# A change to a kernel

A Trainium2 kernel in raw Bass. Each change is traced through the code before it is run; then its result is given, and at the end why.

## The inputs

The reference program's inputs, by name, type and shape:

~~~text
x: float32 [3125, 128]
src: int32 [103125]
dst: int32 [103125]
edge_attr_32: float32 [103125, 32]
edge_attr_64: float32 [103125, 64]
edge_weight: float32 [103125]
L0_gnn_weight: float32 [128, 128]
L0_gnn_bias: float32 [128]
L1_gnn_rad_w0: float32 [64, 256]
L1_gnn_rad_b0: float32 [256]
L1_gnn_rad_w1: float32 [256, 128]
L1_gnn_rad_b1: float32 [128]
L1_gnn_sph_w0: float32 [32, 256]
L1_gnn_sph_b0: float32 [256]
L1_gnn_sph_w1: float32 [256, 128]
L1_gnn_sph_b1: float32 [128]
L1_gnn_wq: float32 [128, 128]
L1_gnn_wk: float32 [128, 128]
L1_gnn_wv: float32 [128, 128]
~~~

## The kernel

This version passes the check below. Parts that the changes do not touch are left out, as marked.

~~~python
from contextlib import ExitStack
import concourse.bass as bass
from concourse import mybir
P = 128
WIN = 42
PARTS = 3
DIGITS = 64
TILES = 4
GE = P * TILES
HEADS, HD = 8, 16
RAD, SPH, HID = 64, 32, 256
EPS = 1e-5
# ... lines 13 to 69 left out
def run_steps(eng, total, step, p=0, unroll=UNROLL, last=LAST):
    turns = (total - FIRST - last) // unroll
    assert FIRST + turns * unroll + last == total and turns > 0
    for c in range(FIRST):
        step(Step(c, p=p, total=total))
    with eng.Fori(0, turns) as i:
        for j in range(unroll):
            step(Step(FIRST + j, unroll, i, p, total))
    for c in range(total - last, total):
        step(Step(c, p=p, total=total))
# ... lines 80 to 83 left out
def build(nc, x, x_pad, src_idx, src_e, dst_e, dst_row, dst_first, cut_e, rad_t, sph_t, w_l0, b_l0, rad_w0, rad_b0,
# ... lines 85 to 102 left out
    assert (DEG_STEPS - FIRST - LAST) % UNROLL == 0
    CHUNKS = -(-NB // CHUNK)
    XS_DVE = 0, NB * 3 // 10, NB * 6 // 10
    XS_ACT = NB * 6 // 10, NB * 8 // 10, NB
    HI = NP // DIGITS
    with ExitStack() as ctx:
# ... lines 109 to 167 left out
        w0_raw = sb("w0_raw", [P, 2, HID])
        w0_hi = sb("w0_hi", [P, 2, HID], F32R)
        w0_lo = sb("w0_lo", [P, 2, HID], F32R)
# ... lines 171 to 238 left out
        s_whi = sem("s_whi")
# ... lines 240 to 242 left out
        s_pre = sem("s_pre")
        s_set = sem("s_set")
# ... lines 245 to 324 left out
        def passes(eng, sweep):
            return eng.value_load(passes_i[0:1, sweep - 1:sweep], min_val=1, max_val=(WINDOWS1, WINDOWS2)[sweep - 1])
        def steps1(eng, step, p):
            run_steps(eng, UNITS, step, p, UNROLL1, LAST1)
        def steps2(eng, step, p):
            run_steps(eng, UNITS, step, p, UNROLL2, LAST2)
# ... lines 331 to 337 left out
        def _(sp):
# ... lines 339 to 345 left out
            sp.wait_ge(s_pre, PRE.passes)
            n_pass1, n_pass2 = passes(sp, 1), passes(sp, 2)
            def load_features(m, mlp, group):
# ... lines 349 to 352 left out
                for j in range(2):
                    sp.dma_start(xraw[j * SPH:(j + 1) * SPH, k, 1, :], sph_t[:, ds(edge, GE)]).then_inc(mlp.s_x[k], 16)
# ... lines 355 to 376 left out
            with sp.Fori(0, n_pass1) as p:
# ... lines 378 to 385 left out
            def load_rows(pair):
                a, h = pair.slot(2), slice(2 * pair.slot(2), 2 * pair.slot(2) + 2)
# ... lines 388 to 418 left out
            for c in range(CHUNKS):
                n, rows = len(blocks(c)), slice(blocks(c)[0] * P, (blocks(c)[-1] + 1) * P)
# ... lines 421 to 423 left out
            for c in range(CHUNKS):
                n, rows = len(blocks(c)), slice(blocks(c)[0] * P, (blocks(c)[-1] + 1) * P)
# ... lines 426 to 456 left out
            with sp.Fori(0, n_pass2) as p:
# ... lines 458 to 461 left out
                sp.sem_inc(s_sp_pass, 1)
                first_loads(p + 1)
            for c in range(CHUNKS):
                sp.wait_ge(s_fnorm, blocks(c)[-1] + 1)
                full = [b for b in blocks(c) if (b + 1) * P <= N]
                if full:
                    sp.dma_start(out[full[0] * P:(full[-1] + 1) * P, :].rearrange("(b p) f -> p b f", p=P),
                                 nodes[:, full[0]:full[-1] + 1, :]).then_inc(s_out, 16)
            if N % P:
                sp.dma_start(out[N // P * P:N, :], nodes[0:N % P, N // P, :]).then_inc(s_out, 16)
            sp.wait_ge(s_out, 16 * (-(-(N // P) // CHUNK) + (1 if N % P else 0)))
        @block.gpsimd
        def _(pool):
            pool.iota(check[:, 0:KEYS], [[1, KEYS]], base=0, channel_multiplier=0,
                      allow_small_or_imprecise_dtypes=True).then_inc(s_const, 1)
            pool.wait_ge(s_const, 1)
            pool.tensor_copy(iota_key[:, :], check[:, 0:KEYS]).then_inc(s_const, 1)
            pool.memset(dig[:, :, COLS:DEG_STEPS * DEG_COLS, :], 255.0).then_inc(s_const, 1)
            pool.iota(iota_win[:, :], [[1, WIN]], base=0, channel_multiplier=0,
                      allow_small_or_imprecise_dtypes=True).then_inc(s_const, 1)
            pool.iota(iota_row[:, :, :], [[PARTS, WIN], [0, PARTS]], base=0, channel_multiplier=0,
                      allow_small_or_imprecise_dtypes=True).then_inc(s_const, 1)
            pool.memset(ones[:, :], 1.0).then_inc(s_const, 1)
            pool.memset(ident[:, :], 0.0).then_inc(s_const, 1)
            pool.wait_ge(s_const, 7)
            pool.affine_select(out=ident[:, :], in_=ident[:, :], compare_op=ALU.not_equal, fill=1.0, base=0,
                               pattern=[[-1, P]], channel_multiplier=1).then_inc(s_const, 1)
            pool.memset(acc[:, :], 0.0).then_inc(s_fill, 1)
            pool.memset(count[:, :], 0.0).then_inc(s_fill, 1)
            done = [0]
            def step(ins):
                done[0] += 1
                ins.then_inc(s_set, 1)
                return done[0]
            def step_wait(v):
                pool.wait_ge(s_set, v)
            pool.wait_ge(s_cast, CAST.dst)
            v = step(pool.tensor_tensor(rel[:, :].rearrange("p (g t) -> p g t", t=2 * TILES),
                                        dst_f[:, :].rearrange("p (g t) -> p g t", t=2 * TILES),
                                        base_f[:, :].unsqueeze(2).to_broadcast([P, PAIRS, 2 * TILES]), ALU.subtract))
            pool.wait_ge(s_cast, CAST.tile)
            step(pool.tensor_tensor(near[:, :], dst_f[:, COLS1:COLS], tile_f[:, :], ALU.subtract))
            whole = (DENSE - LEN1) // LEN
            rest = LEN1 + whole * LEN
            def spans(t):
                return t[:, LEN1:rest].rearrange("p (k t) -> p k t", t=LEN)
            step(pool.tensor_tensor(coff[:, 0:LEN1], tile_f[:, 0:LEN1], tile_f[:, 0:1].to_broadcast([P, LEN1]),
                                    ALU.subtract))
            step(pool.tensor_tensor(spans(coff), spans(tile_f), spans(tile_f)[:, :, 0:1].to_broadcast([P, whole, LEN]),
                                    ALU.subtract))
            v = step(pool.tensor_tensor(coff[:, rest:DENSE], tile_f[:, rest:DENSE],
                                        tile_f[:, rest:rest + 1].to_broadcast([P, DENSE - rest]), ALU.subtract))
            assert 2 + whole == SPANS
            step_wait(v)
            step(pool.tensor_copy(check[:, 0:COLS], rel[:, :]))
            step(pool.tensor_scalar(check[:, COLS:COLS + DENSE], near[:, :], (WIN - 0.4) / NARROW, None, ALU.mult))
            v = step(pool.tensor_scalar(check[:, COLS + DENSE:COLS + 2 * DENSE], coff[:, :],
                                        (WIN - 0.4) / (WIDE - NARROW + 1), None, ALU.mult))
            assert v == SET.rel, v
# ... lines 521 to 529 stand in the diff
                pool.sem_inc(s_go, 1)
                for t in range(TILES):
                    pool.indirect_dma_start(gath[:, k, t * width:(t + 1) * width], None, table,
                                            bass.IndirectOffsetOnAxis(ap=idx[:, pair.slot(4), j * TILES + t:j * TILES + t + 1], axis=0)
                                            ).then_inc(s_gath[k], 16)
            def sweep1(s):
                pool.wait_ge(s_idx1[s.slot(4)], s.round(4) * 16 + 16)
                for j in range(2):
                    if not s.before(2):
                        pool.wait_ge(s_sum1, (s - 2).tick + 1)
                    gather(s, j, s_idx1, s_gath1, gath1, xs_d, D)
            def sweep2(s):
                for pair in pairs2(s):
                    pool.wait_ge(s_idx2[pair.slot(4)], pair.round(4) * 16 + 16)
                    for j in range(2):
                        group = pair.sub(2, j, G)
                        if not group.before(RING2):
                            pool.wait_ge(s_msg, (group - RING2).tick + 1)
                        gather(pair, j, s_idx2, s_gath2, gath2, kv_d, 2 * D)
            def start_over(s_gath, groups, s_again):
                k = len(s_gath)
                pool.sem_inc(s_go, 1)
                pool.inc_swdge_sem(s_gath, [16 * TILES * ((groups + k - 1 - j) // k) for j in range(k)], mode="sub")
                pool.sem_inc(s_again, 1)
            with pool.Fori(0, n_pass1) as p:
                steps1(pool, sweep1, p)
                pool.wait_ge(s_acc1, p * UNITS + UNITS)
                start_over(s_gath1, 2 * UNITS, s_again[0])
            for c in range(CHUNKS):
# ... lines 559 to 564 stand in the diff
                pool.wait_ge(s_kvt[j], 16 * chunks_in(j, 4))
            with pool.Fori(0, n_pass2) as p:
                steps2(pool, sweep2, p)
                pool.wait_ge(s_acc2, p * PAIRS + PAIRS)
                start_over(s_gath2, G, s_again[1])
        @block.scalar
        def _(act):
            for j in range(2):
                act.dma_start(w0_raw[j * RAD:(j + 1) * RAD, 0, :], rad_w0).then_inc(s_wts, 16)
            for j in range(4):
                act.dma_start(w0_raw[j * SPH:(j + 1) * SPH, 1, :], sph_w0).then_inc(s_wts, 16)
            for j, b in enumerate((rad_b1, sph_b1)):
                act.dma_start(b1_rows[j:j + 1, :], b.rearrange("(o f) -> o f", o=1)).then_inc(s_wts, 16)
            for j, b in enumerate((rad_b0, sph_b0)):
                act.dma_start(b0[:, 2 * j:2 * j + 2], b.rearrange("(c p) -> p c", p=P),
                              allow_slow_non_contiguous=True).then_inc(s_wts, 16)
            for j, w in enumerate((rad_w1, sph_w1)):
                act.dma_start(w1[:, 2 * j:2 * j + 2, :], w.rearrange("(c p) f -> p c f", p=P)).then_inc(s_wts, 16)
            act.dma_start(w_l0_sb[:, :], w_l0).then_inc(s_wts, 16)
            act.dma_start(b_l0_sb[:, :], b_l0.partition_broadcast(P)).then_inc(s_wts, 16)
            for j, w in enumerate((wq, wk, wv)):
                act.dma_start(wqkv[:, j * D:(j + 1) * D], w).then_inc(s_wts, 16)
            act.dma_start(nodes[:, :, :], x_pad).then_inc(s_wts, 16)
            act.dma_start(cut[:, :], cut_e).then_inc(s_wts, 16)
            act.wait_ge(s_dst, 32)
            act.activation(base_f[:, :], base_bi[:, :], ACT.Copy).then_inc(s_cast, 1)
            act.activation(dst_f[:, :], dst_ei[:, :], ACT.Copy).then_inc(s_cast, 1)
            act.wait_ge(s_tile, 32)
            act.activation(tile_f[:, :], tile_i[:, :], ACT.Copy).then_inc(s_cast, 1)
            act.activation(relrow0[:, :, :], dst_rowi[:, :, :], ACT.Copy).then_inc(s_cast, 1)
            act.wait_ge(s_wts, WEIGHTS)
            act.activation(w0_hi[:, :, :], w0_raw[:, :, :], ACT.Copy).then_inc(s_whi, 1)
            act.activation(wqkv[:, 0:D], wqkv[:, 0:D], ACT.Copy, scale=1.0 / (HD ** 0.5 * AVG_NEIGHBORS)).then_inc(s_whi, 1)
            act.wait_ge(s_pre, PRE.deg)
            act.activation(dinv[:, :], dinv[:, :], ACT.Sqrt).then_inc(s_degp, 1)
            act.wait_ge(s_pre, PRE.dinv)
            for b in range(XS_ACT[0], NB):
                act.activation(xs_sb[:, b, :], nodes[:, b, :], ACT.Copy, scale=dinv[:, b:b + 1]).then_inc(s_xsa, 1)
            xs_rows = xs_d.rearrange("(b p) f -> p b f", p=P)
            for j in range(2):
                act.wait_ge(s_pre, PRE.xs + j)
                act.dma_start(xs_rows[:, XS_DVE[j]:XS_DVE[j + 1], :],
                              xs_sb[:, XS_DVE[j]:XS_DVE[j + 1], :]).then_inc(s_xs, 16)
                act.wait_ge(s_xsa, XS_ACT[j + 1] - XS_ACT[0])
                act.dma_start(xs_rows[:, XS_ACT[j]:XS_ACT[j + 1], :],
                              xs_sb[:, XS_ACT[j]:XS_ACT[j + 1], :]).then_inc(s_xs, 16)
            act.activation(low_f[:, :], half_i[:, 0, :], ACT.Copy).then_inc(s_cast, 1)
# ... lines 612 to 618 stand in the diff
            def seed_bias(w_ps, mlp):
                act.activation(w_ps.rearrange("p (t f) -> p t f", t=TILES),
                               b1_full[:, :].unsqueeze(1).to_broadcast([P, TILES, D]), ACT.Copy).then_inc(mlp.s_seed, 1)
            def split_hi(s, mlp):
                k = s.slot(mlp.ring)
                act.wait_ge(mlp.s_x[k], (s.round(mlp.ring) + 1) * 48)
                if not s.before(2):
                    act.wait_ge(mlp.s_l1, ((s - 2).tick + 1) * 4)
                act.activation(xsplit[0:RAD, s.slot(2), :, :], xraw[:, k, :, :], ACT.Copy).then_inc(mlp.s_hi, 1)
            def silu(s, mlp):
                hid_ps = hid1_ps if mlp is mlp1 else hid2_ps
                for c in range(4):
                    act.wait_ge(mlp.s_l1, s.tick * 4 + c + 1)
                    if c == 0 and not s.before(2):
                        act.wait_ge(mlp.s_w, (s - 2).tick + 1)
                    act.activation(hid[:, s.slot(2), c, :], hid_ps[s.sub(4, c, 4 * s.total).slot(len(hid_ps))][:, :], ACT.Silu,
                                   bias=b0[:, c:c + 1]).then_inc(mlp.s_silu, 1)
            def activate(s, mlp):
                if s.before(1):
                    split_hi(s, mlp)
                    split_hi(s + 1, mlp)
                    silu(s, mlp)
                if not s.is_last(2):
                    split_hi(s + 2, mlp)
                if not s.is_last():
                    silu(s + 1, mlp)
            def sweep1(s):
                activate(s, mlp1)
                act.wait_ge(mlp1.s_w, s.tick + 1)
                if not s.before(2):
                    act.wait_ge(s_wstore[s.slot(2)], ((s - 2).round(2) + 1) * 16)
                act.activation(w_sb[:, s.slot(2), :], w1_ps[0][:, :], ACT.Copy).then_inc(s_wcopy, 1)
                if not s.is_last():
                    act.wait_ge(s_wcopy, s.tick + 1)
                    seed_bias(w1_ps[0][:, :], mlp1)
                if s.c % SPAN == SPAN - 1:
                    clear_counts(s.span(SPANS) - 1)
                if s.is_last():
                    clear_counts(s.span(SPANS))
            def clear_counts(k):
                act.wait_ge(s_span, k.tick + 1)
                own = counts[:, k.slot(2), :, :]
                act.activation(own, own, ACT.Copy, scale=0.0).then_inc(s_zero, 1)
            with act.Fori(0, n_pass1) as p:
                steps1(act, sweep1, p)
                for j in range(2):
                    act.wait_ge(s_wstore[j], (p + 1) * 16 * ((UNITS + 1 - j) // 2))
                act.wait_ge(s_acc1, p * UNITS + UNITS)
            def root(c, s_var, s_std):
                act.wait_ge(s_var, c + 1)
                r = rstd[:, blocks(c)[0]:blocks(c)[-1] + 1]
                act.activation(r, r, ACT.Sqrt).then_inc(s_std, 1)
            def scaled(c, s_shift, s_norm):
                act.wait_ge(s_shift, c + 1)
                for b in blocks(c):
                    act.activation(nodes[:, b, :], nodes[:, b, :], ACT.Identity, bias=shift[:, b:b + 1],
                                   scale=rstd[:, b:b + 1]).then_inc(s_norm, 1)
            def copy_transposes(c):
                act.wait_ge(s_tr, c + 1)
                cols = slice(0, len(blocks(c)) * P)
                own = slice(blocks(c)[0] * P, (blocks(c)[-1] + 1) * P)
                act.activation(x_t[:, own], bank[2 + c % 2][:, cols], ACT.Copy).then_inc(s_trc, 1)
            def q_hi(c):
                cols = slice(0, len(blocks(c)) * D)
                act.wait_ge(s_projq, c + 1)
                if c >= 4:
                    act.wait_ge(s_qt[c % 4], 48 * (c // 4) + (48 if c % 4 == 1 else 0))
                act.activation(q_parts[:, c % 4, 0, cols], bank[4 + c % 2][:, cols], ACT.Copy).then_inc(s_hi, 1)
            def q_mid(c):
                cols = slice(0, len(blocks(c)) * D)
                act.wait_ge(s_rest, c + 1)
                act.activation(q_parts[:, c % 4, 1, cols], q_rest[:, c % 2, cols], ACT.Copy).then_inc(s_mid, 1)
            def copy_kv(c):
                if c >= 4:
                    act.wait_ge(s_kvt[c % 4], c // 4 * 16)
                for b in blocks(c)[::2]:
                    n = min(2, NB - b)
                    act.wait_ge(s_proj, b + n)
                    act.activation(kv_out[:, c % 4, b % CHUNK:b % CHUNK + n, :].rearrange("p b f -> p (b f)"),
                                   bank[6 + b // 2 % 2][:, 0:n * 2 * D], ACT.Copy).then_inc(s_projc, 1)
            root(0, s_var, s_std)
            root(1, s_var, s_std)
            scaled(0, s_shift, s_norm)
            for c in range(CHUNKS + 1):
                if c < CHUNKS:
                    copy_transposes(c)
                if c + 1 < CHUNKS:
                    scaled(c + 1, s_shift, s_norm)
                if c >= 1:
                    copy_kv(c - 1)
                if c + 2 < CHUNKS:
                    root(c + 2, s_var, s_std)
            for c in range(CHUNKS + 1):
                if c < CHUNKS:
                    q_hi(c)
                if c >= 1:
                    q_mid(c - 1)
            def sweep2(s):
                first = s.sub(4, 0, G)
                for j, m in enumerate(mlps2(s)):
                    activate(m, mlp2)
                    if not m.before(1) and not m.is_last():
# ... lines 721 to 726 stand in the diff
            root(0, s_fvar, s_fstd)
            root(1, s_fvar, s_fstd)
            for c in range(CHUNKS):
                scaled(c, s_fshift, s_fnorm)
                if c + 2 < CHUNKS:
                    root(c + 2, s_fvar, s_fstd)
        @block.tensor
        def _(pe):
            b1_wide = b1_rows[:, :].unsqueeze(1).to_broadcast([2, TILES, D])
            def count_src(s):
                b = s.slot(4)
                pe.wait_ge(s_hot, s.n + 1)
                for t in range(DEG_COLS):
                    half = t % 2 * DIGITS
                    mm = pe.matmul(bank[1][half:half + DIGITS, 0:HI], lo_hot[:, b, t, :], hi_hot[:, b, t, :],
                                   start=(isinstance(s.n, int) and s.n == 0 and t < 2),
                                   stop=(isinstance(s.n, int) and s.n == DEG_STEPS - 1 and t >= DEG_COLS - 2),
                                   skip_group_check=True)
                mm.then_inc(s_degmm, 1)
            run_steps(pe, DEG_STEPS, count_src)
            pe.wait_ge(s_wts, WEIGHTS)
            pe.wait_ge(s_const, 8)
            pe.matmul(bank[4][:, :], ones[0:2, :], b1_wide, start=True, stop=True).then_inc(s_bias, 1)
            pe.wait_ge(s_pre, PRE.viol)
            pe.matmul(bank[0][:, 0:1], ones[:, :], small[:, 2:3], start=True, stop=True).then_inc(s_viol, 1)
# ... lines 752 to 758 stand in the diff
                k = len(hid_ps)
                if 0 in chunks:
                    pe.wait_ge(mlp.s_lo, s.tick + 1)
                for c in chunks:
                    if not s.before(1) or c >= k:
                        pe.wait_ge(mlp.s_silu, s.tick * 4 + c + 1 - k)
                    to = hid_ps[s.sub(4, c, 4 * s.total).slot(k)][:, :]
                    m, cols = c // 2, slice((c % 2) * P, (c % 2) * P + P)
                    mm = pe.matmul(to, w0_hi[:, m, cols], xsplit[:, b, m, :], start=True, stop=(m == 1))
                    if m == 0:
                        mm = pe.matmul(to, w0_lo[:, m, cols], xsplit[:, b, m, :], start=False, stop=True)
                    mm.then_inc(mlp.s_l1, 1)
            def layer2(s, mlp, w_ps, chunks=range(4)):
                b = s.slot(2)
                seeded = 1 if mlp is mlp1 else 2
                if 0 in chunks:
                    if s.before(seeded):
                        pe.matmul(w_ps[:, :], ones[0:2, :], b1_wide, start=True, stop=False, skip_group_check=True)
                    else:
                        earlier = Step(s.c - seeded, s.unroll, s.i, s.p, s.total - seeded)
                        pe.wait_ge(mlp.s_seed, earlier.tick + 1)
                for c in chunks:
                    pe.wait_ge(mlp.s_silu, s.tick * 4 + c + 1)
                    for t in range(TILES):
                        mm = pe.matmul(w_ps[:, t * D:(t + 1) * D], hid[:, b, c, t * P:(t + 1) * P], w1[:, c, :],
                                       start=False, stop=(c == 3), skip_group_check=True)
                if 3 in chunks:
                    mm.then_inc(mlp.s_w, 1)
            def add_tile(rows, b, k):
                first = k if k + 2 < 2 * TILES else k - 2
                at = 2 * WIN - (k - first) * WIN
                return pe.matmul(bank[7][:, at:at + 3 * WIN], rows,
                                 onehot[:, b, first:first + 3, :].rearrange("p t n -> p (t n)"), start=(k == 0),
                                 stop=(k == 2 * TILES - 1), skip_group_check=True)
            def sum1(s):
                b = s.slot(2)
                pe.wait_ge(s_hot1, s.tick + 1)
                if not s.before(1):
                    pe.wait_ge(s_acc1, s.tick)
                if s.c % SPAN == SPAN - 1:
                    pe.wait_ge(s_wide, (s.span(SPANS) - 1).tick + 1)
                if s.is_last():
                    pe.wait_ge(s_wide, s.span(SPANS).tick + 1)
                for j in range(2):
                    k = 2 * b + j
                    pe.wait_ge(s_gath1[k], (s.turn(2) + 1) * 16 * TILES)
                    for t in range(TILES):
                        mm = add_tile(gath1[:, k, t * D:(t + 1) * D], b, j * TILES + t)
                mm.then_inc(s_sum1, 1)
            def count_batch(s, j):
                batch = s.sub(BATCHES, j, BATCHES * (UNITS - 1))
                pe.wait_ge(s_batch, batch.tick + 1)
                if not batch.before(2):
                    pe.wait_ge(s_add, (batch - 2).tick * 2 + 2)
                for t in range(2):
                    mm = pe.matmul(count_ps[j % 2][:, t * KEYS:(t + 1) * KEYS], low_hot[:, 2 * j + t, :],
                                   key_hot[:, 2 * j + t, :], start=True, stop=True, skip_group_check=True)
                mm.then_inc(s_count, 1)
# ... lines 817 to 844 left out
            with pe.Fori(0, n_pass1) as p:
# ... lines 846 to 895 left out
            def expand_q(g):
# ... lines 897 to 902 left out
                for t in range(TILES):
                    to, edges = q_ps[j][:, t * D:(t + 1) * D], slice(t * P, (t + 1) * P)
# ... lines 905 to 948 left out
            with pe.Fori(0, n_pass2) as p:
# ... lines 950 to 956 left out
                    mm = pe.transpose(bank[c % 2][:, at:at + P], acc[:, b * P:(b + 1) * P], ident[:, :])
                mm.then_inc(s_ftr, 1)
        @block.vector
        def _(dve):
            done = [0]
            def pre(ins):
                done[0] += 1
                ins.then_inc(s_pre, 1)
                return done[0]
            def pre_wait(v):
                dve.wait_ge(s_pre, v)
            def pair_bcast(row):
                return row.unsqueeze(2).to_broadcast([P, PAIRS, 2 * TILES])
            def by_pair(t):
                return t.rearrange("p (g t) -> p g t", t=2 * TILES)
            dve.wait_ge(s_const, 3)
            dve.wait_ge(s_src, 16)
            pre(dve.tensor_scalar(dig_i[:, 0, :], src_i[:, :], DIGITS - 1, None, ALU.bitwise_and))
            v = pre(dve.tensor_scalar(dig_i[:, 1, :], src_i[:, :], DIGITS.bit_length() - 1, None, ALU.logical_shift_right))
            pre_wait(v)
            v = pre(dve.tensor_copy(dig[:, :, 0:COLS, :], dig_i[:, :, :].unsqueeze(3).to_broadcast([P, 2, COLS, 2])))
            pre_wait(v)
            def hots(s):
                b = s.slot(4)
                if not s.before(4):
                    dve.wait_ge(s_degmm, (s - 4).n + 1)
                for j, (hot, w) in enumerate(((lo_hot, DIGITS), (hi_hot, HI))):
                    shape = [P, DEG_COLS, w // 2, 2]
                    digits = dig[:, j, ds(s.n * DEG_COLS, DEG_COLS), :].unsqueeze(2).to_broadcast(shape)
                    values = iota_key[:, 0:w].rearrange("p (a k) -> p a k", k=2).unsqueeze(1).to_broadcast(shape)
                    last = dve.tensor_tensor(hot[:, b, :, :].rearrange("p t (a k) -> p t a k", k=2), digits, values,
                                             ALU.is_equal)
                last.then_inc(s_hot, 1)
            run_steps(dve, DEG_STEPS, hots)
            pre(dve.tensor_scalar(half_i[:, 0, :], src_i[:, COLS1:COLS], LO - 1, None, ALU.bitwise_and))
            v = pre(dve.tensor_scalar(half_i[:, 1, :], src_i[:, COLS1:COLS], LO.bit_length() - 1, None, ALU.logical_shift_right))
            assert v == PRE.half, v
            dve.wait_ge(s_degmm, DEG_STEPS)
            for own, half in ((deg, 0), (deg_odd, DIGITS)):
                by_half = bank[1][half:half + DIGITS, 0:HI].rearrange("p (b h) -> p h b", h=2)
                pre(dve.tensor_copy(own[0:DIGITS, :], by_half[:, 0, :]))
                v = pre(dve.tensor_copy(own[DIGITS:P, :], by_half[:, 1, :]))
            pre_wait(v)
            v = pre(dve.tensor_tensor(deg[:, :], deg[:, :], deg_odd[:, :], ALU.add))
            pre_wait(v)
            v = pre(dve.tensor_scalar(dinv[:, :], deg[:, :], 1.0, None, ALU.max))
            assert v == PRE.deg, v
            dve.wait_ge(s_degp, 1)
            v = pre(dve.reciprocal(dinv[:, :], dinv[:, :]))
            pre_wait(v)
            v = pre(dve.scalar_tensor_tensor(out=dinv[:, :], in0=deg[:, :], scalar=0.5, in1=dinv[:, :],
                                             op0=ALU.is_gt, op1=ALU.mult))
            assert v == PRE.dinv, v
            dve.wait_ge(s_wts, WEIGHTS)
            pre_wait(v)
            for j in range(2):
                own = slice(XS_DVE[j], XS_DVE[j + 1])
                v = pre(dve.tensor_tensor(xs_sb[:, own, :], nodes[:, own, :],
# ... lines 1015 to 1027 stand in the diff
            pre_wait(v)
            v = pre(dve.tensor_scalar(small[:, 0:1], small[:, 0:1], WIN - 0.5, None, ALU.is_gt))
            pre_wait(v)
            v = pre(dve.scalar_tensor_tensor(out=small[:, 2:3], in0=small[:, 1:2], scalar=-0.1, in1=small[:, 0:1],
                                             op0=ALU.is_lt, op1=ALU.add))
            assert v == PRE.viol, v
            dve.wait_ge(s_viol, 1)
            v = pre(dve.tensor_scalar(small[:, 3:4], bank[0][:, 0:1], 0.5, None, ALU.is_lt))
            pre_wait(v)
            pre(dve.tensor_scalar(passes_i[:, 0:1], small[0:1, 3:4], float(1 - WINDOWS1), float(WINDOWS1),
                                  ALU.mult, ALU.add))
# ... lines 1039 to 1045 stand in the diff
            pre(dve.tensor_scalar(span_f[:, :], span_f[:, :], small[0:1, 3:4], None, ALU.mult))
            pre(dve.tensor_scalar(coff_i[:, :], coff[0:1, :], small[0:1, 3:4], None, ALU.mult))
            pre(dve.tensor_scalar(small[:, 5:6], small[:, 3:4], float(WIN - NARROW), float(NARROW), ALU.mult, ALU.add))
            v_t = pre(dve.tensor_scalar(tile_f[:, :], tile_f[:, :], small[:, 3:4], None, ALU.mult))
            pre_wait(v)
            pre(dve.tensor_tensor(by_pair(rel0[:, :]), by_pair(dst_f[:, :]), pair_bcast(base_f[:, :]), ALU.subtract))
            pre_wait(v_rb)
            pre(dve.tensor_scalar(relrow0[:, :, :], relrow0[:, :, :], small[0:PAIRS, 4:5], None, ALU.subtract))
            pre_wait(v_t)
            pre(dve.tensor_tensor(near[:, :], dst_f[:, COLS1:COLS], tile_f[:, :], ALU.subtract))
            v = pre(dve.memset(off[:, :], 0.0))
            pre_wait(v)
            n_pass1 = passes(dve, 1)
            def start_pass1(p):
                own = slice(0, COLS1)
                dve.tensor_scalar(base_i[:, :], base_f[0:1, :], off[0:1, 0:1], None, ALU.add).then_inc(s_pass1, 1)
                dve.tensor_scalar(span_i[:, :], span_f[:, :], off[0:1, 0:1], None, ALU.add).then_inc(s_pass1, 1)
                dve.tensor_scalar(rel[:, own], rel0[:, own], off[:, 0:1], None, ALU.subtract).then_inc(s_pass1, 1)
                dve.tensor_scalar(key[:, :], near[:, :], off[:, 0:1], None, ALU.subtract).then_inc(s_pass1, 1)
                dve.wait_ge(s_pass1, p * PASS1 + 4)
                dve.tensor_scalar(check[:, own], rel[:, own], small[:, 5:6], 1024.0, ALU.is_ge, ALU.mult).then_inc(s_pass1, 1)
                dve.tensor_scalar(check[:, COLS:COLS + DENSE], key[:, :], float(NARROW), 1024.0, ALU.is_ge, ALU.mult).then_inc(s_pass1, 1)
                dve.tensor_scalar(check[:, COLS + DENSE:COLS + 2 * DENSE], key[:, :], 0.0, -1024.0, ALU.is_lt,
                                  ALU.mult).then_inc(s_pass1, 1)
                dve.tensor_scalar(off[:, :], off[:, :], float(NARROW), None, ALU.add).then_inc(s_pass1, 1)
                dve.tensor_tensor(key[:, :], key[:, :], hi8[:, :], ALU.add).then_inc(s_pass1, 1)
                dve.wait_ge(s_pass1, p * PASS1 + 9)
                dve.tensor_tensor(rel[:, own], rel[:, own], check[:, own], ALU.add).then_inc(s_pass1, 1)
                dve.tensor_tensor(key[:, :], key[:, :], check[:, COLS:COLS + DENSE], ALU.add).then_inc(s_pass1, 1)
                dve.wait_ge(s_pass1, p * PASS1 + 11)
                dve.tensor_tensor(key[:, :], key[:, :], check[:, COLS + DENSE:COLS + 2 * DENSE], ALU.add).then_inc(s_pass1, 1)
                dve.wait_ge(s_pass1, p * PASS1 + PASS1)
            def next_rows():
                dve.tensor_scalar(relrow[:, :, :], relrow0[:, :, :], off[0:PAIRS, 0:1], float(PARTS),
                                  ALU.subtract, ALU.mult).then_inc(s_rows, 1)
            def start_pass2(p):
                dve.tensor_scalar(base_i[:, :], base_f[0:1, :], off[0:1, 0:1], None, ALU.add).then_inc(s_pass2, 1)
                dve.tensor_scalar(rel[:, :], rel0[:, :], off[:, 0:1], None, ALU.subtract).then_inc(s_pass2, 1)
                dve.wait_ge(s_pass2, p * PASS2 + 2)
                dve.tensor_scalar(off[:, :], off[:, :], float(WIN), None, ALU.add).then_inc(s_pass2, 1)
                dve.wait_ge(s_pass2, p * PASS2 + PASS2)
            def one_hot(s):
                at = rel[:, ds(s.n * 2 * TILES, 2 * TILES)].unsqueeze(2).to_broadcast([P, 2 * TILES, WIN])
                nodes_in = iota_win[:, :].unsqueeze(1).to_broadcast([P, 2 * TILES, WIN])
                return dve.tensor_tensor(onehot[:, s.slot(2), :, :], at, nodes_in, ALU.is_equal)
            def split_lo(s, mlp):
                dve.wait_ge(mlp.s_hi, s.tick + 1)
                k, b = s.slot(mlp.ring), s.slot(2)
                for m in range(2):
                    for half in (slice(0, GE // 2), slice(GE // 2, GE)):
                        last = dve.tensor_tensor(xsplit[RAD:P, b, m, half], xraw[:, k, m, half],
                                                 xsplit[0:RAD, b, m, half].bitcast(F32), ALU.subtract)
                last.then_inc(mlp.s_lo, 1)
            def load(row, first, n, most):
                _, values = nc.values_load_multi_w_load_instructions(
                    row[0:1, ds(first, n)], engines=[mybir.EngineType.DVE], min_val=0, max_val=most,
                    skip_runtime_bounds_check_because="the rows hold node numbers and offsets checked against the width")
                return values
            def add_window(base, width, ps, s_sum, value, s_acc, tick):
# ... lines 1105 to 1166 left out
            with dve.Fori(0, n_pass1) as p:
# ... lines 1168 to 1171 left out
            def statistics(c, row, s_row, rows_done, s_bn, s_mv):
                own = blocks(c)
                for b in range(own[0], own[-1] + 3):
                    if b in own:
                        row(b)
                    if b - 1 in own:
                        dve.wait_ge(s_row, rows_done(b - 1))
                        dve.bn_stats(stats[:, b - 1, :], nodes[:, b - 1, :]).then_inc(s_bn, 1)
                    if b - 2 in own:
                        dve.wait_ge(s_bn, b - 1)
                        dve.bn_aggr(meanvar[:, b - 2, :], stats[:, b - 2, :]).then_inc(s_mv, 1)
            def variance(c, s_mv, s_var):
                own = slice(blocks(c)[0], blocks(c)[-1] + 1)
                dve.wait_ge(s_mv, own.stop)
                dve.tensor_scalar(rstd[:, own], meanvar[:, own, 1], EPS, None, ALU.add).then_inc(s_var, 1)
            def inverse(c, s_std, s_inv):
                own = slice(blocks(c)[0], blocks(c)[-1] + 1)
                dve.wait_ge(s_std, c + 1)
                dve.reciprocal(rstd[:, own], rstd[:, own]).then_inc(s_inv, 1)
# ... lines 1191 to 1198 left out
            def scale_and_shift(c, s_std, s_inv, s_shift):
                own = slice(blocks(c)[0], blocks(c)[-1] + 1)
                inverse(c, s_std, s_inv)
                dve.wait_ge(s_inv, c + 1)
                dve.scalar_tensor_tensor(out=shift[:, own], in0=meanvar[:, own, 0], scalar=-1.0, in1=rstd[:, own],
                                         op0=ALU.mult, op1=ALU.mult).then_inc(s_shift, 1)
            def rest_of_q(c):
                cols = slice(0, len(blocks(c)) * D)
# ... lines 1207 to 1209 left out
                dve.tensor_tensor(q_rest[:, c % 2, cols], bank[4 + c % 2][:, cols], q_parts[:, c % 4, 0, cols],
                                  ALU.subtract).then_inc(s_rest, 1)
            def low_of_q(c):
                cols = slice(0, len(blocks(c)) * D)
                dve.wait_ge(s_mid, c + 1)
                dve.tensor_tensor(q_parts[:, c % 4, 2, cols], q_rest[:, c % 2, cols], q_parts[:, c % 4, 1, cols],
                                  ALU.subtract).then_inc(s_lo, 1)
# ... lines 1217 to 1231 left out
            v_off = pre(dve.memset(off[:, :], 0.0))
# ... lines 1233 to 1311 left out
                if not last:
                    one_hot_t(g + 3)
                times_cutoff(g)
                message(g)
                times_w(g + 1, m=m[0])
                if not last:
                    times_k(g + 2)
                head_sums(g + 1)
                if not s.before(1):
                    add_pair(pairs[0] - 1, bases[0])
                times_cutoff(g + 1)
                if not last:
                    one_hot(pairs[1])
                message(g + 1)
                if last:
                    add_pair(pairs[0], bases[1])
                    return
                split_lo(m[2] + 1, mlp2)
                one_hot_t(g + 4)
                times_w(g + 2, m=m[1])
                times_k(g + 3)
                head_sums(g + 2)
                add_pair(pairs[0], bases[-1])
                times_cutoff(g + 2)
                one_hot_t(g + 5)
                message(g + 2)
                if not s.is_last(2):
                    split_lo(m[2] + 2, mlp2)
                    one_hot_t(g + 6)
                one_hot(pairs[1] + 1)
                times_k(g + 4)
            pre_wait(v_off)
            n_pass2 = passes(dve, 2)
            dve.wait_ge(s_clear, 1)
            dve.wait_ge(s_part, 16)
            with dve.Fori(0, n_pass2) as p:
                start_pass2(p)
                steps2(dve, sweep2, p)
                dve.wait_ge(s_relrow, p * 16 + 16)
                next_rows()
                dve.wait_ge(s_acc2, p * PAIRS + PAIRS)
                dve.wait_ge(s_again[1], p + 1)
            def layer1_row(b):
                if b % CHUNK == 0:
                    c = b // CHUNK
                    rows = nodes[:, b:blocks(c)[-1] + 1, :].rearrange("p b f -> p (b f)")
                    dve.wait_ge(s_ftr, c + 1)
                    dve.tensor_tensor(rows, rows, bank[c % 2][:, 0:len(blocks(c)) * D], ALU.add).then_inc(s_frow, 1)
            for c in range(CHUNKS):
                statistics(c, layer1_row, s_frow, lambda b: b // CHUNK + 1, s_fbn, s_fmv)
                variance(c, s_fmv, s_fvar)
                if c >= 1:
                    scale_and_shift(c - 1, s_fstd, s_finv, s_fshift)
            scale_and_shift(CHUNKS - 1, s_fstd, s_finv, s_fshift)
PASS1 = 12
PASS2 = 3
class PRE:
    half = 5
# ... lines 1370 to 1381 stand in the diff
    all = 6
def _pad(a, n, fill):
    import numpy as np
    out = np.full((n,) + a.shape[1:], fill, a.dtype)
    out[:a.shape[0]] = a
    return out
def kernel(**inputs):
    import numpy as np
    import concourse.bacc as bacc
    from concourse.bass_utils import run_bass_kernel_spmd
    a = {k: np.asarray(v) for k, v in inputs.items()}
    n, e = a["x"].shape[0], a["src"].shape[0]
    groups = -(-e // GE)
    groups += groups % 2
    ep, nb = groups * GE, -(-n // P)
    src, dst = _pad(a["src"], ep, n), _pad(a["dst"], ep, n)
    cut = _pad(a["edge_weight"], ep, 0)
    def columns(v):
        return np.ascontiguousarray(v.reshape(-1, P).T)
    arrays = {
        "x": a["x"],
        "x_pad": np.ascontiguousarray(_pad(a["x"], nb * P, 0).reshape(nb, P, -1).transpose(1, 0, 2)),
        "src_idx": columns(src).reshape(P, groups, TILES),
        "src_e": columns(src),
        "dst_e": columns(dst),
        "dst_row": dst.reshape(groups, GE),
        "dst_first": np.ascontiguousarray(dst.reshape(-1, 2 * GE)[:, 0]).reshape(1, -1),
        "cut_e": columns(cut),
        "rad_t": np.ascontiguousarray(_pad(a["edge_attr_64"], ep, 0).T),
        "sph_t": np.ascontiguousarray(_pad(a["edge_attr_32"], ep, 0).T),
        "w_l0": a["L0_gnn_weight"], "b_l0": a["L0_gnn_bias"],
        "wq": a["L1_gnn_wq"], "wk": a["L1_gnn_wk"], "wv": a["L1_gnn_wv"],
    }
    for m in ("rad", "sph"):
        for w in ("w0", "b0", "w1", "b1"):
            arrays[f"{m}_{w}"] = a[f"L1_gnn_{m}_{w}"]
    nc = bacc.Bacc("TRN2", target_bir_lowering=False, num_devices=1)
    args = {k: nc.dram_tensor(f"in_{k}", v.shape, mybir.dt.from_np(v.dtype), kind="ExternalInput").ap()
            for k, v in arrays.items()}
    args["out"] = nc.dram_tensor("out_0", a["x"].shape, F32, kind="ExternalOutput").ap()
    build(nc, **args)
    r = run_bass_kernel_spmd(nc, [{f"in_{k}": v for k, v in arrays.items()}], core_ids=[0])
    return r.results[0]["out_0"]
~~~

## The check

Each version is built for the chip and then run in the instruction-level simulator with its race detector on. The run must end, and the outputs must be finite and agree with the reference within bounds. A version can fail by a data race, a semaphore race, a deadlock, NaN or inf, wrong values, a read of memory that it has not written, or a refusal by the build. The simulator fills memory that was never written with NaN and refuses most reads of bytes that still belong to an earlier tile.

## Change 1, to the kernel above

~~~diff
--- before.py
+++ after.py
@@ -521,9 +521,17 @@
             step(pool.tensor_copy(span_f[0:1, 0:1], tile_f[0:1, 0:1]))
             step(pool.tensor_copy(span_f[0:1, 1:1 + whole], spans(tile_f)[0:1, :, 0]))
             v = step(pool.tensor_copy(span_f[0:1, 1 + whole:2 + whole], tile_f[0:1, rest:rest + 1]))
-            assert v == SET.all, v
+            assert v == SET.spans, v
+            pool.wait_ge(s_whi, 1)
+            v = step(pool.tensor_tensor(w0_lo[:, :, :], w0_raw[:, :, :], w0_hi[:, :, :].bitcast(F32), ALU.subtract))
+            step_wait(v)
+            for j in (1, 3):
+                own = slice(j * SPH, (j + 1) * SPH)
+                v = step(pool.tensor_tensor(w0_hi[own, 1, :], w0_raw[own, 1, :], w0_hi[own, 1, :].bitcast(F32), ALU.subtract))
+            assert v == SET.w0, v
+            step_wait(v)
             pool.wait_ge(s_pre, PRE.passes)
-            n_pass1, n_pass2 = passes(pool, 1), passes(pool, 2)
+            n_pass1 = passes(pool, 1)
             pool.wait_ge(s_xs, 64)
             def gather(pair, j, s_idx, s_gath, gath, table, width):
                 k = pair.sub(2, j, 2 * pair.total).slot(len(s_gath))
@@ -559,6 +567,7 @@
                 own = nodes[:, blocks(c)[0]:blocks(c)[-1] + 1, :]
                 pool.tensor_tensor(own, own, b_l0_sb[:, :].unsqueeze(1).to_broadcast([P, len(blocks(c)), D]),
                                    ALU.add).then_inc(s_biased, 1)
+            n_pass2 = passes(pool, 2)
             pool.wait_ge(s_conv, CHUNKS)
             pool.memset(acc[:, :], 0.0).then_inc(s_clear, 1)
             for j in range(4):
@@ -612,7 +621,7 @@
             act.activation(hi8[:, :], half_i[:, 1, :], ACT.Copy, scale=float(NARROW)).then_inc(s_cast, 1)
             act.activation(table[:, :], b0[:, 0:1], ACT.Silu).then_inc(s_table, 1)
             act.wait_ge(s_pre, PRE.passes)
-            n_pass1, n_pass2 = passes(act, 1), passes(act, 2)
+            n_pass1 = passes(act, 1)
             act.wait_ge(s_bias, 1)
             act.activation(b1_full[:, :], bank[4][:, 0:D], ACT.Copy).then_inc(s_biasc, 1)
             act.wait_ge(s_biasc, 1)
@@ -721,6 +730,7 @@
                         group = first + (j or -1)
                         act.wait_ge(s_qkw, group.tick + 1)
                         seed_bias(w2_ps[(m - 1).slot(2)][:, :], mlp2)
+            n_pass2 = passes(act, 2)
             with act.Fori(0, n_pass2) as p:
                 steps2(act, sweep2, p)
                 act.wait_ge(s_acc2, p * PAIRS + PAIRS)
@@ -752,7 +762,7 @@
             pe.wait_ge(s_pre, PRE.passes)
             n_pass1, n_pass2 = passes(pe, 1), passes(pe, 2)
             pe.wait_ge(s_whi, 2)
-            pe.wait_ge(s_pre, PRE.w0)
+            pe.wait_ge(s_set, SET.w0)
             pe.wait_ge(s_biasc, 1)
             def layer1(s, mlp, chunks=range(4)):
                 b, hid_ps = s.slot(2), hid1_ps if mlp is mlp1 else hid2_ps
@@ -1015,13 +1025,6 @@
                                           dinv[:, own].unsqueeze(2).to_broadcast([P, own.stop - own.start, D]),
                                           ALU.mult))
                 assert v == PRE.xs + j, v
-            dve.wait_ge(s_whi, 1)
-            v = pre(dve.tensor_tensor(w0_lo[:, :, :], w0_raw[:, :, :], w0_hi[:, :, :].bitcast(F32), ALU.subtract))
-            pre_wait(v)
-            for j in (1, 3):
-                own = slice(j * SPH, (j + 1) * SPH)
-                v = pre(dve.tensor_tensor(w0_hi[own, 1, :], w0_raw[own, 1, :], w0_hi[own, 1, :].bitcast(F32), ALU.subtract))
-            assert v == PRE.w0, v
             dve.wait_ge(s_set, SET.rel)
             pre(dve.tensor_reduce(small[:, 0:1], check, AX.X, ALU.max))
             v = pre(dve.tensor_reduce(small[:, 1:2], check, AX.X, ALU.min))
@@ -1039,7 +1042,7 @@
             v = pre(dve.tensor_scalar(passes_i[:, 1:2], small[0:1, 3:4], float(1 - WINDOWS2), float(WINDOWS2),
                                       ALU.mult, ALU.add))
             assert v == PRE.passes, v
-            dve.wait_ge(s_set, SET.all)
+            dve.wait_ge(s_set, SET.spans)
             dve.wait_ge(s_cast, CAST.all)
             v = pre(dve.tensor_scalar(base_f[:, :], base_f[:, :], small[:, 3:4], None, ALU.mult))
             v_rb = pre(dve.tensor_scalar(small[0:PAIRS, 4:5], relrow0[:, 0, 0:1], small[0:PAIRS, 3:4], None, ALU.mult))
@@ -1370,12 +1373,12 @@
     deg = 11
     dinv = 13
     xs = 14
-    w0 = 18
-    viol = 22
-    passes = 25
+    viol = 19
+    passes = 22
 class SET:
     rel = 8
-    all = 11
+    spans = 11
+    w0 = 14
 class CAST:
     dst = 2
     tile = 3
~~~

### Trace

1. The diff in order.
   - Pool, line 521: `SET.all` becomes `SET.spans`. A wait on `s_whi`, one subtract into `w0_lo`, a `step_wait`, two subtracts into `w0_hi` and another `step_wait` are added. `n_pass2` leaves this line.
   - Pool, line 559: `n_pass2` is loaded after the chunk loop, before the `s_conv` wait.
   - Act, line 612: only `n_pass1` is loaded.
   - Act, line 721: `n_pass2` is loaded before the second loop.
   - PE: `s_pre >= PRE.w0` becomes `s_set >= SET.w0`.
   - DVE, line 1015: the `s_whi` wait, three `pre` instructions and one `pre_wait` are removed.
   - DVE, line 1039: the wait is renamed to `SET.spans`.
   - Constants: `viol` 22 to 19, `passes` 25 to 22, `spans` 11, `w0` 14, and `PRE.w0` is gone.

2. DVE count of `s_pre`. `dig_i` takes 1 and 2, `dig` 3, `half_i` 4 and 5 (`PRE.half`). The four copies out of bank 1 take 6 to 9, the add 10 and the max 11 (`PRE.deg`). The reciprocal is 12 and the masked multiply 13 (`PRE.dinv`). The two `xs_sb` multiplies are 14 and 15 (`PRE.xs + j`). Now the two reductions of `check` are 16 and 17, the `is_gt` 18, the `is_lt`/add 19, which equals `viol`. `small[:, 3:4]` is 20, and the two `passes_i` writes are 21 and 22, which equals `passes`. Every printed assertion holds.

3. Pool count of `s_set`. `rel` is 1, `near` 2, the three `coff` writes 3 to 5, the three `check` writes 6 to 8 (`SET.rel`). The three `span_f` copies are 9 to 11 (`SET.spans`). The new `w0_lo` is 12, and the loop over j = 1, 3 gives 13 and 14 (`SET.w0`). The assertions hold, and 14 is the last printed increment, so the PE wait can be met exactly.

4. Are the inputs of the new Pool subtract ready? `w0_raw` is loaded by act DMAs on `s_wts`. Act runs `act.wait_ge(s_wts, WEIGHTS)` and then writes `w0_hi` with the first increment of `s_whi`. The second increment comes from the `wqkv` scaling behind it on the same engine. ScalarE is strict FIFO, so value 1 belongs to the `w0_hi` copy. Pool's `wait_ge(s_whi, 1)` therefore covers both operands, the raw bytes through act's wait on the weights.

5. Order inside Pool. `w0_lo = raw - hi` must read all of `w0_hi` before the residual overwrites it. After the first subtract, `step_wait(v)` waits for 12. Then j = 1 gives partitions 32 to 63 and j = 3 gives 96 to 127, column group 1 only. These are disjoint from each other, and each reads and writes identical addresses elementwise. The Trainium skill's GPSIMD page warns that consecutive Pool instructions are no barrier between cores; here the dependent instruction has the semaphore wait. Could the second residual race the first? Their partitions do not meet, so no.

6. Are the numbers the same? The expressions are identical to the removed DVE ones: same operands, same dtypes, same slices. Partitions 0–31 and 64–95 of `w0_hi[:, 1]` keep the rounded value and the other two blocks hold the residual, as layer 1 expects with `sph_w0` loaded four times.

7. Operand legality on Pool. All three tensors come from `sb(...)`, so no PSUM is touched. Output is F32R and inputs are F32 or F32 by bitcast. The Trainium skill does not say how GpSimd rounds to F32R, nor does it forbid it. The matrix operand is still written by an instruction whose output dtype is F32R. Starts 32 and 96 with 32 partitions cover whole cores (2–3 and 6–7). Nothing printed makes this a refusal; it remains some uncertainty.

8. PE's reads. `layer1` reads `w0_hi[:, m, cols]` and `w0_lo[:, 0, cols]`. PE waits `s_whi >= 2`, which covers act's write, and `s_set >= 14`. Does 14 imply 12 and 13? Pool issues 14 only after waiting for 12. Each increment counts one finished instruction, so 14 needs all of them. Covered.

9. Waits that go with the removed DVE block. `dve.wait_ge(s_whi, 1)` protected only `w0` reads, and no printed later DVE line reads `w0_*`. The removed `pre_wait(v)` waited for 16, after `xs_sb`. The next DVE instructions read `check` after `s_set >= 8` and write `small`. Does anything need `xs_sb` to be finished on DVE itself? `xs_sb` is read by act's DMAs, behind `s_pre >= 14` and `>= 15`. The following `pre_wait(v)` before `is_gt` waits for 17, so the reductions are visible to their readers.

10. Could the chunk loop on Pool, adding bias into `nodes`, now overtake DVE's read of `nodes` for `xs_sb`? Pool first passes `s_pre >= 22`, which includes 14 and 15, and `s_xs >= 64`. Act's own `nodes` reads in `XS_ACT` precede its stores counted in `s_xs`. Ordered.

11. Deadlock question: Pool now waits on act before reaching `PRE.passes`. Act, up to the `s_whi` increment, waits on `s_dst`, `s_tile` and `s_wts`, all DMA. Up to `PRE.passes` DVE needs Pool only for `s_const` and `s_set >= 8`, and right after it for `>= 11`; all are issued before the new wait. PE waits for `s_set` 14 after `PRE.passes`, which DVE reaches with `s_viol` from PE issued earlier. Pool needs nothing from PE for 14. No cycle appears.

12. Late `n_pass2` loads. `passes_i` is written at 21 and 22, and both engines waited for `PRE.passes` before `n_pass1`. Is it overwritten before the later read? DVE already loads `passes(dve, 2)` just before its own second sweep, after pass 1, so the value lives that long. No printed line writes `passes_i` again; its allocation is among the lines left out. Both names are bound before their `Fori`: `n_pass2` on Pool precedes `with pool.Fori(0, n_pass2)`, and act's likewise. Pool's code between uses only `n_pass1`.

13. Name leftovers. `PRE.w0` and `SET.all` have no printed use after the change. Pool's loop names `own`, `j` and `v` are not captured by the later helpers, which bind their own.

14. Lifetime of `w0_raw`: it is now read on Pool, behind `s_whi >= 1`. It has its own `sb` entry and no printed writer other than the load. Space does not grow.

15. Weighing. No fault was found. The riskiest new access is Pool overwriting parts of `w0_hi` while its earlier contents feed `w0_lo`, and PE reading both afterwards. `step_wait(v)` at 12 closes the first and `pe.wait_ge(s_set, SET.w0)` at 14 the second. The residual doubt is F32R output on GpSimd. The forecast is that the version will pass.

Verdict before the run: it passes the check (chance of passing: 88 in 100).

### Result

The version passed the check. It also gave the right result on a Trainium2 chip.

## Why change 1 passed

A near version failed with a data race:

~~~text
RaceCondition: Serialization hazard (Pool instruction with Q7 core 0 reading SBUF partitions 32-47 then Pool instruction with Q7 core 2 reading SBUF partitions 32-47): the earlier instruction is Pool instruction #28 and engine Pool is only synchronized with Pool instructions through #27 when the current instruction issues; two Q7 cores both reading, or both writing, the same 16 SBUF partitions at the same time can corrupt data and hang the Pool engine (seen on trn2 hardware). Make the Pool engine wait for the earlier instruction's completion before it issues the current one.
Earlier instruction:
[cut]
~~~

From that version to this one:

~~~diff
--- before.py
+++ after.py
@@ -530,4 +530,5 @@
                 v = step(pool.tensor_tensor(w0_hi[own, 1, :], w0_raw[own, 1, :], w0_hi[own, 1, :].bitcast(F32), ALU.subtract))
             assert v == SET.w0, v
+            step_wait(v)
             pool.wait_ge(s_pre, PRE.passes)
             n_pass1 = passes(pool, 1)
~~~

The weak spot is the partition-sliced work on Pool. Cores are counted from the operand's start partition, so in the j = 1 subtract (partitions 32 to 63) core 0 reads 32-47. In an operand starting at 0, core 2 reads 32-47. The hazard message says that two cores both reading, or both writing, the same 16 partitions can corrupt data and hang Pool, and asks for a completion wait between the instructions.

On the way in, `w0_lo` covers the full range, and `step_wait(v)` at 12 separates it from j = 1. Between j = 1 and j = 3 the partitions are disjoint. On the way out, the `step_wait(v)` after `assert v == SET.w0, v` waits for 14, so both residuals are complete.

The near version lacks only that line. Its message fits: #28 is likely the j = 1 subtract, and #27, through which Pool was synchronized, likely `w0_lo`, covered by the wait for 12. The later instruction is not named. It is likely an early `indirect_dma_start`, whose offsets in `idx` likely span all partitions; the first two turns skip the `s_sum1` wait. `pool.wait_ge(s_pre, PRE.passes)` gives no help, because DVE reaches 22 without needing `s_set` above 11. PE's wait for `SET.w0` orders PE, not Pool's next instruction.

The trace in hindsight. The forecast was right, but the trace never names the hazard that the final wait closes. Steps 3, 5, 8 and 11 support the pass through the counts, the wait for 12, PE's wait for 14 and the absence of a cycle.

Step 7 is false: "cover whole cores (2–3 and 6–7)". Counted from the start partition, each 32-partition slice uses cores 0 and 1. Step 15 credits the waits at 12 and on PE and omits Pool's own wait for 14, the line the near version lacks.

Step 12 rested partly on the left-out allocation of `passes_i`. The result settles the doubt over F32R output on GpSimd: it built, and gave the right result on the chip.

To carry over. When work on a partition slice moves to Pool, count the Q7 cores from each operand's start partition, and check for a Pool completion wait both before and after it wherever a neighbouring Pool instruction gives the same 16 partitions to another core, both reading or both writing.
